# Deeper software pipelining of the attention heads and an earlier weight split in the relational loop, across the engines of a two-layer graph network kernel

A Trainium2 kernel in raw Bass, reviewed for correctness before it was run.

## The reference

~~~python
import numpy as np
import jax
import jax.numpy as jnp
def _softmax(x, axis=-1):
    return jax.nn.softmax(x, axis=axis)
def _gelu(x):
    return jax.nn.gelu(x, approximate=True)
def _silu(x):
    return jax.nn.silu(x)
def _sigmoid(x):
    return jax.nn.sigmoid(x)
def _layernorm(x, axis=-1, eps=1e-05):
    m = jnp.mean(x, axis=axis, keepdims=True)
    v = jnp.var(x, axis=axis, keepdims=True)
    return (x - m) / jnp.sqrt(v + eps)
def _scatter_add(tgt, idx, src, axis=0):
    return tgt.at[idx].add(src)
def _segment_sum(src, seg, n):
    return jax.ops.segment_sum(src, seg, n)
kernel_name = 'mk_gnn_resnorm_d2_gnn_r8_33d477'
def setup_inputs(seed: int=0):
    np.random.seed(seed)
    _w = jnp.asarray
    def _rec_inputs():
        import jax
        import jax.numpy as jnp
        _gk = jax.random.key(seed)
        x = -0.0005963 + 1.001 * jax.random.normal(jax.random.fold_in(_gk, 1), (384, 1024), jnp.float32)
        _s = jax.random.randint(jax.random.fold_in(_gk, 2), (3072,), 0, 384, jnp.int32)
        _d = jax.random.randint(jax.random.fold_in(_gk, 3), (3072,), 0, 384, jnp.int32)
        _loop = jnp.arange(384, dtype=jnp.int32)
        src = jnp.concatenate([_s, _d, _loop])
        dst = jnp.concatenate([_d, _s, _loop])
        _o = jnp.argsort(dst, stable=True)
        src = src[_o]
        dst = dst[_o]
        edge_type_5 = jax.random.randint(jax.random.fold_in(_gk, 12), (6528,), 0, 5, jnp.int32)
        edge_type_8 = jax.random.randint(jax.random.fold_in(_gk, 13), (6528,), 0, 8, jnp.int32)
        return (x, src, dst, edge_type_5, edge_type_8)
    x, src, dst, edge_type_5, edge_type_8 = _rec_inputs()
    def _L0_gnn_setup():
        import jax, jax.numpy as jnp
        import numpy as np
        N = 384
        E = 12288
        IN_F = 1024
        OUT_F = 1024
        H = 16
        D = OUT_F // H
        NUM_ETYPES = 4
        def _build_mask(edge_index, edge_type, edge_type_weights, dtype):
            src, dst = (edge_index[0], edge_index[1])
            w = jax.nn.softplus(edge_type_weights)
            mask = jnp.full((N, N), -jnp.inf, dtype=dtype)
            mask = mask.at[src, dst].set(w[edge_type - 1])
            diag = jnp.diagonal(mask)
            idx = jnp.arange(N)
            mask = mask.at[idx, idx].set(jnp.where(jnp.isneginf(diag), w[3], diag))
            return mask
        key = jax.random.key(seed)
        ks = jax.random.split(key, 20)
        p = lambda k, shape: jax.random.normal(k, shape, dtype=jnp.float32) * 0.02
        return {'x': jax.random.normal(ks[0], (N, IN_F), dtype=jnp.float32), 'edge_index': jax.random.randint(ks[1], (2, E), 0, N), 'edge_type': jax.random.randint(ks[2], (E,), 1, NUM_ETYPES + 1), 'edge_type_weights': jnp.ones((NUM_ETYPES,), jnp.float32) + 0.1 * jax.random.normal(ks[3], (NUM_ETYPES,), dtype=jnp.float32), 'wq': p(ks[4], (OUT_F, IN_F)), 'bq': p(ks[5], (OUT_F,)), 'wk': p(ks[6], (OUT_F, IN_F)), 'bk': p(ks[7], (OUT_F,)), 'wv': p(ks[8], (OUT_F, IN_F)), 'bv': p(ks[9], (OUT_F,)), 'wiq': p(ks[10], (OUT_F, OUT_F)), 'biq': p(ks[11], (OUT_F,)), 'wik': p(ks[12], (OUT_F, OUT_F)), 'bik': p(ks[13], (OUT_F,)), 'wiv': p(ks[14], (OUT_F, OUT_F)), 'biv': p(ks[15], (OUT_F,)), 'wo': p(ks[16], (OUT_F, OUT_F)), 'bo': p(ks[17], (OUT_F,))}
    _L0_gnn_all = _L0_gnn_setup()
    _L0_gnn_in = {k: v for k, v in _L0_gnn_all.items() if k in ('edge_type_weights', 'wq', 'bq', 'wk', 'bk', 'wv', 'bv', 'wiq', 'biq', 'wik', 'bik', 'wiv', 'biv', 'wo', 'bo')}
    del _L0_gnn_all
    def _L1_gnn_setup():
        import jax, jax.numpy as jnp
        import numpy as np
        N, D, R, E = (1250, 1024, 8, 10000)
        def _rgcn(x, edge_index, edge_type, weight, root, bias):
            src, dst = (edge_index[0], edge_index[1])
            msgs = x[src]
            out = x @ root + bias
            n = x.shape[0]
            for r in range(weight.shape[0]):
                mask = (edge_type == r).astype(x.dtype)
                sums = jax.ops.segment_sum(msgs * mask[:, None], dst, num_segments=n)
                cnt = jax.ops.segment_sum(mask, dst, num_segments=n)
                mean = sums / jnp.maximum(cnt, 1.0)[:, None]
                out = out + mean @ weight[r]
            return out
        key = jax.random.key(seed)
        ks = jax.random.split(key, 8)
        s = 1.0 / np.sqrt(D)
        x = jax.random.normal(ks[0], (N, D), dtype=jnp.float32)
        edge_index = jax.random.randint(ks[1], (2, E), 0, N, dtype=jnp.int64)
        edge_type = jax.random.randint(ks[2], (E,), 0, R, dtype=jnp.int64)
        weight = jax.random.normal(ks[3], (R, D, D), dtype=jnp.float32) * s
        root = jax.random.normal(ks[4], (D, D), dtype=jnp.float32) * s
        bias = jnp.zeros((D,), dtype=jnp.float32)
        w_gate = jax.random.normal(ks[5], (2 * D, D), dtype=jnp.float32) * (1.0 / np.sqrt(2 * D))
        b_gate = jnp.zeros((D,), dtype=jnp.float32)
        return {'x': x, 'edge_index': edge_index, 'edge_type': edge_type, 'weight': weight, 'root': root, 'bias': bias, 'w_gate': w_gate, 'b_gate': b_gate}
    _L1_gnn_all = _L1_gnn_setup()
    _L1_gnn_in = {k: v for k, v in _L1_gnn_all.items() if k in ('weight', 'root', 'bias', 'w_gate', 'b_gate')}
    del _L1_gnn_all
    return {'x': x, 'src': src, 'dst': dst, 'edge_type_5': edge_type_5, 'edge_type_8': edge_type_8, 'L0_gnn_edge_type_weights': _L0_gnn_in['edge_type_weights'], 'L0_gnn_wq': _L0_gnn_in['wq'], 'L0_gnn_bq': _L0_gnn_in['bq'], 'L0_gnn_wk': _L0_gnn_in['wk'], 'L0_gnn_bk': _L0_gnn_in['bk'], 'L0_gnn_wv': _L0_gnn_in['wv'], 'L0_gnn_bv': _L0_gnn_in['bv'], 'L0_gnn_wiq': _L0_gnn_in['wiq'], 'L0_gnn_biq': _L0_gnn_in['biq'], 'L0_gnn_wik': _L0_gnn_in['wik'], 'L0_gnn_bik': _L0_gnn_in['bik'], 'L0_gnn_wiv': _L0_gnn_in['wiv'], 'L0_gnn_biv': _L0_gnn_in['biv'], 'L0_gnn_wo': _L0_gnn_in['wo'], 'L0_gnn_bo': _L0_gnn_in['bo'], 'L1_gnn_weight': _L1_gnn_in['weight'], 'L1_gnn_root': _L1_gnn_in['root'], 'L1_gnn_bias': _L1_gnn_in['bias'], 'L1_gnn_w_gate': _L1_gnn_in['w_gate'], 'L1_gnn_b_gate': _L1_gnn_in['b_gate']}
def reference(x, src, dst, edge_type_5, edge_type_8, L0_gnn_edge_type_weights, L0_gnn_wq, L0_gnn_bq, L0_gnn_wk, L0_gnn_bk, L0_gnn_wv, L0_gnn_bv, L0_gnn_wiq, L0_gnn_biq, L0_gnn_wik, L0_gnn_bik, L0_gnn_wiv, L0_gnn_biv, L0_gnn_wo, L0_gnn_bo, L1_gnn_weight, L1_gnn_root, L1_gnn_bias, L1_gnn_w_gate, L1_gnn_b_gate):
    import jax
    import jax.numpy as jnp
    def _L0_gnn_ref(x, edge_index, edge_type, edge_type_weights, wq, bq, wk, bk, wv, bv, wiq, biq, wik, bik, wiv, biv, wo, bo):
        import jax, jax.numpy as jnp
        import numpy as np
        N = 384
        E = 12288
        IN_F = 1024
        OUT_F = 1024
        H = 16
        D = OUT_F // H
        NUM_ETYPES = 4
        def _build_mask(edge_index, edge_type, edge_type_weights, dtype):
            src, dst = (edge_index[0], edge_index[1])
            w = jax.nn.softplus(edge_type_weights)
            mask = jnp.full((N, N), -jnp.inf, dtype=dtype)
            mask = mask.at[src, dst].set(w[edge_type - 1])
            diag = jnp.diagonal(mask)
            idx = jnp.arange(N)
            mask = mask.at[idx, idx].set(jnp.where(jnp.isneginf(diag), w[3], diag))
            return mask
        q = x @ wq.T + bq
        k = x @ wk.T + bk
        v = x @ wv.T + bv
        q2 = (q @ wiq.T + biq).reshape(N, H, D).transpose(1, 0, 2)
        k2 = (k @ wik.T + bik).reshape(N, H, D).transpose(1, 0, 2)
        v2 = (v @ wiv.T + biv).reshape(N, H, D).transpose(1, 0, 2)
        mask = _build_mask(edge_index, edge_type, edge_type_weights, x.dtype)
        scale = 1.0 / np.sqrt(D).astype(np.float32)
        scores = jnp.einsum('hnd,hmd->hnm', q2, k2) * scale + mask[None]
        attn = jax.nn.softmax(scores, axis=-1)
        out = jnp.einsum('hnm,hmd->hnd', attn, v2)
        out = out.transpose(1, 0, 2).reshape(N, OUT_F)
        return out @ wo.T + bo
    def _L1_gnn_ref(x, edge_index, edge_type, weight, root, bias, w_gate, b_gate):
        import jax, jax.numpy as jnp
        import numpy as np
        N, D, R, E = (1250, 1024, 8, 10000)
        def _rgcn(x, edge_index, edge_type, weight, root, bias):
            src, dst = (edge_index[0], edge_index[1])
            msgs = x[src]
            out = x @ root + bias
            n = x.shape[0]
            for r in range(weight.shape[0]):
                mask = (edge_type == r).astype(x.dtype)
                sums = jax.ops.segment_sum(msgs * mask[:, None], dst, num_segments=n)
                cnt = jax.ops.segment_sum(mask, dst, num_segments=n)
                mean = sums / jnp.maximum(cnt, 1.0)[:, None]
                out = out + mean @ weight[r]
            return out
        u = _rgcn(x, edge_index, edge_type, weight, root, bias)
        z = jnp.concatenate([u, x], axis=1) @ w_gate + b_gate
        h = jnp.tanh(u) * z + x * (1.0 - z)
        return h
    edge_index = jnp.stack([src, dst])
    x = _layernorm(x + _L0_gnn_ref(x, edge_index, edge_type_5, L0_gnn_edge_type_weights, L0_gnn_wq, L0_gnn_bq, L0_gnn_wk, L0_gnn_bk, L0_gnn_wv, L0_gnn_bv, L0_gnn_wiq, L0_gnn_biq, L0_gnn_wik, L0_gnn_bik, L0_gnn_wiv, L0_gnn_biv, L0_gnn_wo, L0_gnn_bo), axis=-1)
    x = _layernorm(x + _L1_gnn_ref(x, edge_index, edge_type_8, L1_gnn_weight, L1_gnn_root, L1_gnn_bias, L1_gnn_w_gate, L1_gnn_b_gate), axis=-1)
    return x
_drawn_inputs = setup_inputs
def setup_inputs(seed=0):
    import zlib
    import numpy as np
    out = dict(_drawn_inputs(seed))
    spreads = {'L1_gnn_bias': (0.0, 0.1), 'L1_gnn_b_gate': (0.0, 0.1)}
    factors = {'L0_gnn_edge_type_weights': 7.133,
     'L0_gnn_wq': 4.044,
     'L0_gnn_bq': 8.0,
     'L0_gnn_wk': 4.031,
     'L0_gnn_bk': 8.0,
     'L0_gnn_bv': 4.884,
     'L0_gnn_wiq': 4.038,
     'L0_gnn_biq': 8.0,
     'L0_gnn_wik': 4.039,
     'L0_gnn_bik': 8.0,
     'L0_gnn_biv': 2.991}
    for name, (base, spread) in spreads.items():
        noise = np.random.default_rng([zlib.crc32(name.encode()), seed]).standard_normal(out[name].shape)
        drawn = base * np.exp(spread * noise) if base else spread * noise
        out[name] = jnp.asarray(drawn.astype(out[name].dtype))
    for name, factor in factors.items():
        out[name] = (out[name] * factor).astype(out[name].dtype)
    return out
~~~

## The kernel before

This version passed the check below.

Parts that the change does not touch are left out, as marked.

~~~python
import concourse.bass as bass
from concourse import mybir
from contextlib import ExitStack
F32 = mybir.dt.float32
F32R = mybir.dt.float32r
BF16 = mybir.dt.bfloat16
F16 = mybir.dt.float16
I32 = mybir.dt.int32
ALU = mybir.AluOpType
ACT = mybir.ActivationFunctionType
AX = mybir.AxisListType
P = 128
N = 384
NT = N // P
D = 1024
KT = D // P
H = 16
DH = D // H
E = 6528
EC = E // P
R = 8
EPS = 1e-5
HALF = 512
UNIT = KT * P
RING = 4
U_F1 = 0
U_F2 = 3 * KT
U_WO = 6 * KT
U_ROOT = 7 * KT
U_REL = 8 * KT
U_GX = U_REL + R * KT
U_GU = U_GX + KT
UNITS = U_GU + KT
OH = 3
HALVES = ((0, 27), (27, EC))
FIELD = 4096
FIELD_BITS = 12
ABSENT = -1e30
SCORE_SCALE = 1.0 / (DH ** 0.5)
def build(nc, x_nat, x_t, edges, keys_src, keys_dst, type_w, bias_f, bo, bias, b_gate, weights, out):
    ctx = ExitStack()
    with ctx:
# ... lines 43 to 45 left out
        def region(size):
            at = place[0]
            place[0] += (size + 31) // 32 * 32
            return at
        def sb(name, cols, dt, at=None, parts=P):
            size = cols * (2 if dt in (BF16, F16) else 4)
            if at is None:
                at = region(size)
            return nc.alloc_sbuf_tensor_at(name, [parts, cols], dt, offset=at)
# ... lines 55 to 57 left out
        ACTS = KT * N
# ... lines 59 to 70 left out
        logit = sb("logit", 2 * NT * N, F32, z1)
        prob = sb("prob", 2 * NT * N, F32, z1 + 2 * NT * N * 4)
        pt_hi = sb("pt_hi", 2 * NT * N, F32R, z1 + 4 * NT * N * 4)
        pt_lo = sb("pt_lo", 2 * NT * N, F32R, z1 + 6 * NT * N * 4)
# ... lines 75 to 120 left out
        C_SRC, C_DST, C_CODE, C_REL = (i * EC for i in range(4))
# ... lines 122 to 137 left out
        bank = [ctx.enter_context(nc.psum_tensor(f"bank{i}", [P, HALF], F32)) for i in range(8)]
        def sem(name):
            return ctx.enter_context(nc.semaphore(name))
        raw_loaded = [sem(f"raw_loaded{j}") for j in range(RING)]
        hi_split = sem("hi_split")
        lo_split = sem("lo_split")
        unit_done = sem("unit_done")
        x_loaded = sem("x_loaded")
        small_loaded = sem("small_loaded")
# ... lines 147 to 170 left out
        rsum = sem("rsum")
        prob_ready = sem("prob_ready")
        p_turned = sem("p_turned")
        pt_hi_made = sem("pt_hi_made")
# ... lines 175 to 215 left out
        def _(sp):
            sp.dma_start(xt_raw[:, :], x_t).then_inc(x_loaded, 16)
            for j in range(RING):
                sp.dma_start(raw[:, j * UNIT:(j + 1) * UNIT], weights[j]).then_inc(raw_loaded[j], 16)
            sp.dma_start(bias_col[:, :], bias_f).then_inc(small_loaded, 16)
            sp.dma_start(erow_i[:, :], edges).then_inc(small_loaded, 16)
# ... lines 222 to 224 left out
            def load(u, j):
                sp.wait_ge(lo_split, u - RING + 1)
                sp.dma_start(raw[:, j * UNIT:(j + 1) * UNIT],
                             weights[bass.ds(u, 1)].rearrange("a p n -> (a p) n")).then_inc(raw_loaded[j], 16)
            with sp.Fori(1, U_WO // RING + 1) as i:
                for j in range(RING):
# ... lines 231 to 234 left out
            sp.dma_start(row_bias[:, :], bo.partition_broadcast(P)).then_inc(bo_loaded, 16)
            with sp.Fori(U_WO // RING + 1, U_REL // RING) as i:
                for j in range(RING):
                    load(i * RING + j, j)
            sp.wait_ge(xb_made, 1)
            sp.dma_start(row_bias[:, :], bias.partition_broadcast(P)).then_inc(rb_loaded, 16)
            with sp.Fori(U_REL // RING, UNITS // RING) as i:
                for j in range(RING):
                    load(i * RING + j, j)
            sp.wait_ge(u_made, 2 * NT)
            sp.dma_start(row_bias[:, :], b_gate.partition_broadcast(P)).then_inc(bg_loaded, 16)
            for t in range(NT):
                sp.wait_ge(out_made, t + 1)
                sp.dma_start(out[t], result[:, t * D:(t + 1) * D]).then_inc(stored, 16)
            sp.wait_ge(stored, 16 * NT)
        @block.gpsimd
        def _(pool):
            g = nc.gpsimd
            g.memset(ident[:, :], 0.0).then_inc(const_made, 1)
            g.memset(ones[:, :], 1.0).then_inc(const_made, 1)
            g.memset(nhalf[:, :], -0.5).then_inc(const_made, 1)
            g.iota(iota_i[:, :], pattern=[[1, N]], base=0, channel_multiplier=0).then_inc(const_made, 1)
            g.iota(erow_s[:, 0:P], pattern=[[0, P]], base=CODE0, channel_multiplier=4).then_inc(const_made, 1)
            pool.wait_ge(const_made, 5)
            g.affine_select(out=ident[:, :], in_=ident[:, :], compare_op=ALU.not_equal, fill=1.0, base=0,
                            pattern=[[-1, P]], channel_multiplier=1).then_inc(const_made, 1)
            g.affine_select(out=later[:, :], in_=ones[:, :], compare_op=ALU.is_gt, fill=0.0, base=0,
                            pattern=[[1, P]], channel_multiplier=-1).then_inc(const_made, 1)
            def split_lo(u, j):
                pool.wait_ge(hi_split, u + 1)
                s = slice(j * UNIT, (j + 1) * UNIT)
                g.tensor_tensor(w_lo[:, s], raw[:, s], w_hi[:, s], ALU.subtract).then_inc(lo_split, 1)
            with pool.Fori(0, U_WO // RING + 1) as i:
                for j in range(RING):
                    split_lo(i * RING + j, j)
            for h in range(H):
                b = h % 2
                pool.wait_ge(rsum, h + 1)
                for t in range(NT):
                    s = slice((b * NT + t) * N, (b * NT + t + 1) * N)
                    r = sm[:, 12 * b + 9 + t:12 * b + 10 + t]
                    g.tensor_scalar(prob[:, s], prob[:, s], r, None, ALU.mult).then_inc(prob_ready, 1)
            with pool.Fori(U_WO // RING + 1, U_ROOT // RING) as i:
                for j in range(RING):
                    split_lo(i * RING + j, j)
            for j in range(RING):
                split_lo(U_ROOT + j, j)
            def inv_std(n):
                pool.wait_ge(var_made, n + 1)
                t = n % NT
                g.tensor_tensor(rstd[:, t:t + 1], vare[:, t:t + 1], nhalf[:, t:t + 1],
                                ALU.pow).then_inc(rstd_made, 1)
            for t in range(NT):
                inv_std(t)
            with pool.Fori(U_ROOT // RING + 1, UNITS // RING) as i:
                for j in range(RING):
                    split_lo(i * RING + j, j)
            for t in range(NT):
                inv_std(NT + t)
        @block.scalar
        def _(act):
            a = nc.scalar
            def split_hi(u, j, i):
                act.wait_ge(raw_loaded[j], 16 * (i + 1))
                s = slice(j * UNIT, (j + 1) * UNIT)
                a.activation(w_hi[:, s], raw[:, s], ACT.Copy).then_inc(hi_split, 1)
            def split_unit(u):
                if u < UNITS:
                    if u >= RING:
                        act.wait_ge(unit_done, u - RING + 1)
                    split_hi(u, u % RING, u // RING)
            act.wait_ge(x_loaded, 16)
            for c in range(2):
                s = slice(c * ACTS // 2, (c + 1) * ACTS // 2)
                a.activation(xt_hi[:, s], xt_raw[:, s], ACT.Copy).then_inc(x_hi, 1)
                if c == 0:
                    split_unit(0)
            for u in range(1, RING):
                split_unit(u)
            act.wait_ge(tw_dve, 1)
            a.activation(tw2[:, :], tw2[:, :], ACT.Exp).then_inc(tw_act, 1)
            act.wait_ge(tw_dve, 2)
            a.activation(tw2[:, :], tw2[:, :], ACT.Ln).then_inc(tw_act, 1)
            def split_next(first_round, j):
                act.wait_ge(raw_loaded[j % RING], (first_round + j // RING + 2) * 16)
                s = slice(j % RING * UNIT, (j % RING + 1) * UNIT)
                a.activation(w_hi[:, s], raw[:, s], ACT.Copy).then_inc(hi_split, 1)
            with act.Fori(0, 3) as i:
                for j in range(KT):
                    u = i * KT + j
                    act.wait_ge(unit_done, u + 1)
                    a.activation(t1_hi[:, bass.ds(u * N, N)], bank[j % RING][:, 0:N], ACT.Identity,
                                 bias=bias_col[:, bass.ds(u, 1)]).then_inc(f_hi, 1)
                    split_next(i * 2, j)
            with act.Fori(0, 2) as i:
                for j in range(KT):
                    u = i * KT + j
                    act.wait_ge(unit_done, u + U_F2 + 1)
                    a.activation(t2_hi[:, bass.ds(u * N, N)], bank[j % RING][:, 0:N], ACT.Identity,
                                 bias=bias_col[:, bass.ds(u + U_F2, 1)]).then_inc(f_hi, 1)
                    split_next(i * 2 + U_F2 // RING, j)
            for j in range(KT):
                u = U_F2 + 2 * KT + j
                act.wait_ge(unit_done, u + 1)
                if j == 0:
                    act.wait_ge(mask_made, 1)
                a.activation(v2t[:, j * N:(j + 1) * N], bank[j % RING][:, 0:N], ACT.Identity,
                             bias=bias_col[:, u:u + 1]).then_inc(v_ev, 1)
                split_unit(u + RING)
            for n in range(2 * NT):
                act.wait_ge(v_turned, n + 1)
                a.activation(v2_hi[:, n * HALF:(n + 1) * HALF], bank[4 + n % 4][:, :],
                             ACT.Copy).then_inc(v_hi, 1)
            def softmax(h):
                b = h % 2
                act.wait_ge(negmax, h + 1)
                if h >= 2:
                    act.wait_ge(p_turned, NT * (h - 1))
                for t in range(NT):
                    s = slice((b * NT + t) * N, (b * NT + t + 1) * N)
                    a.activation(prob[:, s], logit[:, s], ACT.Exp, scale=SCORE_SCALE,
                                 bias=sm[:, 12 * b + 3 + t:12 * b + 4 + t],
                                 accum_out=sm[:, 12 * b + 6 + t:12 * b + 7 + t]).then_inc(exp_done, 1)
            def take_pt(h):
                b = h % 2
                for m in range(NT):
                    act.wait_ge(p_turned, NT * h + m + 1)
                    if h >= 2 and m == 0:
                        act.wait_ge(pv_done, h - 1)
                    s = slice((b * NT + m) * N, (b * NT + m + 1) * N)
                    a.activation(pt_hi[:, s], bank[4 + m][:, 0:N], ACT.Copy).then_inc(pt_hi_made, 1)
            def take_o(h):
                act.wait_ge(pv_done, h + 1)
                q = slice(DH * (h % 2), DH * (h % 2) + DH)
                s = slice(h // 2 * N, (h // 2 + 1) * N)
                a.activation(o_hi[q, s], bank[7][q, 0:N], ACT.Copy).then_inc(o_hi_made, 1)
            for h in range(H + 1):
                if h < H:
                    softmax(h)
                if h >= 1:
                    take_pt(h - 1)
                    take_o(h - 1)
            for n in range(2 * 4):
                act.wait_ge(oh_used, OH + used_after(n))
                for t in range(NT):
                    m = n * NT + t
                    if m >= 2:
                        act.wait_ge(hist_decoded, m - 1)
                    a.activation(both_i[:, (m % 2) * N:(m % 2 + 1) * N], bank[(n % 2) * NT + t][:, 0:N],
                                 ACT.Copy).then_inc(hist_cast, 1)
            for u in range(U_WO + RING, U_ROOT + RING):
                split_unit(u)
            for k in range(KT):
                act.wait_ge(x1_turned, k + 1)
                a.activation(x1t_hi[:, k * N:(k + 1) * N], bank[6 + k % 2][:, 0:N],
                             ACT.Copy).then_inc(x1t_hi_made, 1)
            for r in range(R):
                if U_ROOT + RING + r < U_REL + RING:
                    split_unit(U_ROOT + RING + r)
                act.wait_ge(a_norm, r + 1)
                s = slice(r * NT * N, (r + 1) * NT * N)
                a.activation(a_hi[:, s], a_cnt[:, s], ACT.Copy).then_inc(a_hi_made, 1)
            act.wait_ge(a_ready, R)
            a.activation(x1h_hi[:, :], x1[:, :], ACT.Copy).then_inc(x1h_hi_made, 1)
            def take_mean(n, k):
                act.wait_ge(agg_done, n + 1)
                act.wait_ge(unit_done, n + (U_REL - 1))
                b = k % 2
                a.activation(mean_hi[:, b * N:(b + 1) * N], bank[6 + b][:, 0:N],
                             ACT.Copy).then_inc(mean_hi_made, 1)
            with act.Fori(0, R) as r:
                for k in range(KT):
                    n = r * KT + k
                    take_mean(n, k)
                    act.wait_ge(unit_done, n + (U_REL + 1))
                    split_next(r * 2 + U_REL // RING, k)
            for k in range(KT):
                act.wait_ge(u_turned, k + 1)
                a.activation(ut_hi[:, k * N:(k + 1) * N], bank[6 + k % 2][:, 0:N],
                             ACT.Copy).then_inc(ut_hi_made, 1)
            for t in range(NT):
                s = slice(t * D, (t + 1) * D)
                a.activation(gated[:, s], u_nat[:, s], ACT.Tanh).then_inc(tanh_made, 1)
                split_unit(U_GX + RING + t)
            for u in range(U_GX + RING + NT, UNITS):
                split_unit(u)
        @block.vector
        def _(v):
            d = nc.vector
            chained = [0]
            def after(ins):
                chained[0] += 1
                ins.then_inc(dve, 1)
                v.wait_ge(dve, chained[0])
            d.memset(dup_junk[:, :], 0.0).then_inc(f_lo, RING)
            d.memset(sm[:, :], 0.0).then_inc(oh_used, OH)
            d.memset(rstd[:, :], 0.0).then_inc(mean_ready, 1)
            for c in range(2):
                s = slice(c * ACTS // 2, (c + 1) * ACTS // 2)
                v.wait_ge(x_hi, c + 1)
                d.tensor_tensor(xt_lo[:, s], xt_raw[:, s], xt_hi[:, s], ALU.subtract).then_inc(x_ready, 1)
            v.wait_ge(small_loaded, 48)
            v.wait_ge(const_made, 5)
            d.tensor_copy(iota16[:, :], iota_i[:, :]).then_inc(rows_cast, 1)
            d.tensor_copy(erow_f[:, 0:2 * P], erow_i[:, 0:2 * P]).then_inc(rows_cast, 1)
            d.tensor_copy(erow_f[:, 3 * P:4 * P], erow_i[:, 3 * P:4 * P]).then_inc(rows_cast, 1)
            after(d.tensor_scalar(erow_s[:, P:2 * P], erow_i[:, 2 * P:3 * P], 3, None, ALU.add))
            after(d.tensor_scalar(erow_s[:, 2 * P:3 * P], erow_s[:, P:2 * P], 3, None, ALU.bitwise_and))
            after(d.tensor_tensor(erow_s[:, P:2 * P], erow_s[:, 2 * P:3 * P], erow_s[:, 0:P], ALU.add))
            d.tensor_scalar(erow_f[:, 2 * P:3 * P].bitcast(I32), erow_s[:, P:2 * P], 23, None,
                            ALU.logical_shift_left).then_inc(rows_cast, 1)
            after(d.tensor_scalar(tw3[:, :], tw[:, :], -1.0, None, ALU.mult))
            d.tensor_tensor(tw2[:, :], tw[:, :], tw3[:, :], ALU.min).then_inc(tw_dve, 1)
            v.wait_ge(tw_act, 1)
            d.tensor_scalar(tw2[:, :], tw2[:, :], 1.0, None, ALU.add).then_inc(tw_dve, 1)
            v.wait_ge(tw_act, 2)
            v.wait_ge(tw_dve, 2)
            after(d.tensor_scalar(tw3[:, :], tw[:, :], 0.0, None, ALU.max))
            after(d.tensor_tensor(tw3[:, :], tw3[:, :], tw2[:, :], ALU.add))
            after(d.tensor_scalar(tw[:, :], tw3[:, :], 1.0 / SCORE_SCALE, None, ALU.mult))
            v.wait_ge(cols_turned, 4)
            after(d.tensor_copy(cols[:, :], bank[7][:, 0:4 * EC]))
            after(d.scalar_tensor_tensor(key_col[:, :], cols[:, C_SRC:C_SRC + EC], float(N),
                                         cols[:, C_DST:C_DST + EC], ALU.mult, ALU.add))
            for p in range(R // 2):
                a_ = w_rel[:, p * EC:(p + 1) * EC]
                rel = cols[:, C_REL:C_REL + EC]
                after(d.tensor_scalar(a_, rel, float(2 * p + 1), float(FIELD), ALU.is_equal, ALU.mult))
                after(d.scalar_tensor_tensor(a_, rel, float(2 * p), a_, ALU.is_equal, ALU.add))
            v.wait_ge(keys_loaded, 32)
            after(d.scalar_tensor_tensor(key_row[:, :], key_src[:, :], float(N), key_dst[:, :],
                                         ALU.mult, ALU.add))
            def find_later(c):
                d.scalar_tensor_tensor(dup_junk[:, :], key_row[:, bass.ds(c * P, P)],
                                       key_col[:, bass.ds(c, 1)], later[:, :],
                                       ALU.is_equal, ALU.mult, accum_out=dup[:, bass.ds(c, 1)])\
                 .then_inc(dve, 1)
            chained0 = chained[0]
# ... lines 473 to 489 left out
            after(d.scalar_tensor_tensor(w_code[:, :], dup[:, :], 0.0, cols[:, C_CODE:C_CODE + EC],
                                         ALU.is_equal, ALU.mult))
            with v.Fori(0, 2) as i:
                for j in range(KT):
# ... lines 494 to 499 left out
            def one_hots(c, n, slot, w, w_at):
                v.wait_ge(oh_used, n + 1)
                s = slice(slot * N, (slot + 1) * N)
                d.tensor_scalar(src_oh[:, s], iota16[:, :], cols[:, bass.ds(c + C_SRC, 1)], None,
                                ALU.is_equal).then_inc(oh_ready, 1)
                d.tensor_scalar(dst_oh[:, s], iota16[:, :], cols[:, bass.ds(c + C_DST, 1)],
                                w[:, bass.ds(c + w_at, 1)], ALU.is_equal, ALU.mult).then_inc(oh_ready, 1)
            with v.Fori(0, EC // OH) as i:
                for j in range(OH):
                    one_hots(i * OH + j, i * OH + j, j, w_code, 0)
            v.wait_ge(oh_used, OH + EC)
            for t in range(NT):
                s = slice(t * N, (t + 1) * N)
                after(d.tensor_scalar(m_code[:, s], bank[4 + t][:, 0:N].bitcast(I32), 23, None,
                                      ALU.logical_shift_right))
            for t in range(NT):
                q = m_code[:, t * N + t * P:t * N + (t + 1) * P]
                after(d.scalar_tensor_tensor(q, ident[:, :], 3.0, q, ALU.mult, ALU.max))
            after(d.tensor_scalar(m_kind[:, :], m_code[:, :], 3, None, ALU.bitwise_and))
            after(d.tensor_scalar(mask[:, :], m_code[:, :], 0.0, ABSENT, ALU.is_equal, ALU.mult))
            for kind in range(4):
                after(d.tensor_scalar(m_part[:, :], m_kind[:, :], float(kind), tw[:, kind:kind + 1],
                                      ALU.is_equal, ALU.mult))
                ins = d.tensor_tensor(mask[:, :], mask[:, :], m_part[:, :], ALU.add)
                if kind < 3:
                    after(ins)
                else:
                    ins.then_inc(mask_made, 1)
            v.wait_ge(mask_made, 1)
            for n in range(2 * NT):
                s = slice(n * HALF, (n + 1) * HALF)
                v.wait_ge(v_hi, n + 1)
                d.tensor_tensor(v2_lo[:, s], bank[4 + n % 4][:, :], v2_hi[:, s],
                                ALU.subtract).then_inc(v_ready, 1)
            def logits(h):
                b = h % 2
                if h >= 2:
                    v.wait_ge(exp_done, NT * (h - 1))
                for t in range(NT):
                    m = h * NT + t
                    v.wait_ge(score_done, m + 1)
                    d.tensor_tensor_reduce(logit[:, (b * NT + t) * N:(b * NT + t + 1) * N],
                                           bank[m % 4][:, 0:N], mask[:, t * N:(t + 1) * N],
                                           1.0, ABSENT * 10, ALU.add, ALU.max,
                                           sm[:, 12 * b + t:12 * b + t + 1]).then_inc(logit_made, 1)
                v.wait_ge(logit_made, NT * (h + 1))
                d.tensor_scalar(sm[:, 12 * b + 3:12 * b + 6], sm[:, 12 * b:12 * b + 3], -SCORE_SCALE, None,
                                ALU.mult).then_inc(negmax, 1)
            def sums(h):
                b = h % 2
                v.wait_ge(exp_done, NT * (h + 1))
                d.reciprocal(sm[:, 12 * b + 9:12 * b + 12], sm[:, 12 * b + 6:12 * b + 9]).then_inc(rsum, 1)
            def take_pt_lo(h):
                b = h % 2
                for m in range(NT):
                    v.wait_ge(pt_hi_made, NT * h + m + 1)
                    s = slice((b * NT + m) * N, (b * NT + m + 1) * N)
                    d.tensor_tensor(pt_lo[:, s], bank[4 + m][:, 0:N], pt_hi[:, s],
                                    ALU.subtract).then_inc(pt_ready, 1)
            def take_o_lo(h):
                v.wait_ge(o_hi_made, h + 1)
                q = slice(DH * (h % 2), DH * (h % 2) + DH)
                s = slice(h // 2 * N, (h // 2 + 1) * N)
                d.tensor_tensor(o_lo[q, s], bank[7][q, 0:N], o_hi[q, s], ALU.subtract).then_inc(o_ready, 1)
            for h in range(H + 1):
                if h < H:
                    logits(h)
                    sums(h)
                if h >= 1:
                    take_pt_lo(h - 1)
                    take_o_lo(h - 1)
            decoded = [0]
            def decode(n):
                half, p = divmod(n, 4)
                for t in range(NT):
                    m = n * NT + t
                    v.wait_ge(hist_cast, m + 1)
                    both = both_i[:, (m % 2) * N:(m % 2 + 1) * N]
                    d.tensor_scalar(low_i[:, :], both, FIELD - 1, None, ALU.bitwise_and)\
                     .then_inc(dve, 1)
                    d.tensor_scalar(high_i[:, :], both, FIELD_BITS, None, ALU.logical_shift_right)\
                     .then_inc(hist_decoded, 1)
                    chained[0] += 1
                    v.wait_ge(dve, chained[0])
                    v.wait_ge(hist_decoded, m + 1)
                    for r, part in ((2 * p, low_i), (2 * p + 1, high_i)):
                        q = a_cnt[:, (r * NT + t) * N:(r * NT + t + 1) * N]
                        if half == 0:
                            ins = d.tensor_copy(q, part[:, :])
                        else:
                            ins = d.tensor_tensor(q, q, part[:, :], ALU.add)
                        after(ins)
            used = EC
            for n in range(8):
                half, p = divmod(n, 4)
                c0, c1 = HALVES[half]
                with v.Fori(0, (c1 - c0) // OH) as i:
                    for j in range(OH):
                        one_hots(i * OH + (c0 + j), i * OH + (used + j), j, w_rel, p * EC)
                used += c1 - c0
                if n >= 1:
                    decode(n - 1)
            decode(7)
            d.tensor_copy(dup_junk[:, 0:1], sm[:, 0:1]).then_inc(cnt_made, 1)
            v.wait_ge(xres_loaded, 16)
            v.wait_ge(bo_loaded, 16)
            for t in range(NT):
                ins = d.tensor_tensor(x1[:, t * D:(t + 1) * D], x1[:, t * D:(t + 1) * D], row_bias[:, :],
                                      ALU.add)
                after(ins)
            d.tensor_copy(dup_junk[:, 0:1], sm[:, 0:1]).then_inc(xb_made, 1)
            def norm_stats(n, t, src):
# ... lines 612 to 615 left out
                after(d.bn_aggr(mv[:, 2 * t:2 * t + 2], stats[:, 12 * t:12 * t + 12]))
                d.tensor_scalar(vare[:, t:t + 1], mv[:, 2 * t + 1:2 * t + 2], EPS, None,
                                ALU.add).then_inc(var_made, 1)
            v.wait_ge(unit_done, U_ROOT)
            for t in range(NT):
                for half in range(2):
# ... lines 622 to 626 left out
            for t in range(NT):
                v.wait_ge(rstd_made, t + 1)
                s = slice(t * D, (t + 1) * D)
                d.tensor_scalar(x1[:, s], x1[:, s], mv[:, 2 * t:2 * t + 1], rstd[:, t:t + 1],
                                ALU.subtract, ALU.mult).then_inc(x1_made, 1)
            for k in range(KT):
                v.wait_ge(x1t_hi_made, k + 1)
# ... lines 634 to 636 left out
            def normalise(r):
                rc = rcount[:, (r % 2) * N:(r % 2 + 1) * N]
                v.wait_ge(cnt_summed, r + 1)
                after(d.tensor_scalar(rc, bank[6 + r % 2][:, 0:N], 1.0, None, ALU.max))
                after(d.reciprocal(rc, rc))
                for t in range(NT):
                    q = a_cnt[:, (r * NT + t) * N:(r * NT + t + 1) * N]
                    ins = d.tensor_tensor(q, q, rc, ALU.mult)
                    if t < NT - 1:
                        after(ins)
# ... lines 647 to 665 left out
            v.wait_ge(rb_loaded, 16)
            v.wait_ge(unit_done, U_GX)
            for n in range(2 * NT):
                s = slice(n * HALF, (n + 1) * HALF)
# ... lines 670 to 677 left out
            for t in range(NT):
                s = slice(t * D, (t + 1) * D)
                v.wait_ge(tanh_made, t + 1)
                after(d.tensor_tensor(gated[:, s], gated[:, s], x1[:, s], ALU.subtract))
                after(d.tensor_tensor(fixed[:, s], gated[:, s], row_bias[:, :], ALU.mult))
                after(d.scalar_tensor_tensor(fixed[:, s], x1[:, s], 2.0, fixed[:, s], ALU.mult, ALU.add))
            for t in range(NT):
                v.wait_ge(z_summed, t + 1)
                for half in range(2):
                    s = slice(t * D + half * HALF, t * D + (half + 1) * HALF)
                    after(d.tensor_tensor(result[:, s], bank[2 * t + half][:, :], gated[:, s], ALU.mult))
                s = slice(t * D, (t + 1) * D)
                after(d.tensor_tensor(result[:, s], result[:, s], fixed[:, s], ALU.add))
                norm_stats(NT, t, result)
                v.wait_ge(rstd_made, NT + t + 1)
                d.tensor_scalar(result[:, s], result[:, s], mv[:, 2 * t:2 * t + 1], rstd[:, t:t + 1],
                                ALU.subtract, ALU.mult).then_inc(out_made, 1)
        @block.tensor
        def _(pe):
# ... lines 697 to 702 left out
            def f_unit(u, j, src_hi, src_lo, at):
                pe.wait_ge(lo_split, u + 1)
                for k in range(KT):
                    w = slice((j % RING) * UNIT + k * P, (j % RING) * UNIT + (k + 1) * P)
                    m = bass.ds(at + k * N, N)
                    last = three(bank[j % RING][:, 0:N], w_hi[:, w], w_lo[:, w], src_hi[:, m], src_lo[:, m],
                                 k == 0, k == KT - 1)
                last.then_inc(unit_done, 1)
            pe.wait_ge(f_lo, 1)
            f_unit(0, 0, xt_hi, xt_lo, 0)
# ... lines 713 to 757 left out
                for q in range(4):
                    o = half * 4 + q
                    last = nc.tensor.transpose(bank[4 + n % 4][:, q * P:(q + 1) * P],
                                               v2t[:, o * N + t * P:o * N + (t + 1) * P], ident[:, :])
                last.then_inc(v_turned, 1)
            pe.wait_ge(v_ready, 2 * NT)
            def scores(h):
                q = slice(DH * (h % 2), DH * (h % 2) + DH)
                for t in range(NT):
                    m = h * NT + t
                    if m >= 4:
                        pe.wait_ge(logit_made, m - 3)
                    n0 = h // 2 * N
                    sq = slice(n0 + t * P, n0 + (t + 1) * P)
                    sk = slice(ACTS + n0, ACTS + n0 + N)
                    three(bank[m % 4][:, 0:N], t2_hi[q, sq], t2_lo[q, sq], t2_hi[q, sk], t2_lo[q, sk],
                          True, True).then_inc(score_done, 1)
            def turn_p(h):
                b = h % 2
                for m in range(NT):
                    if h >= 1:
                        pe.wait_ge(pt_ready, NT * (h - 1) + m + 1)
                    for t in range(NT):
                        pe.wait_ge(prob_ready, NT * h + t + 1)
                        s0 = (b * NT + t) * N + m * P
                        last = nc.tensor.transpose(bank[4 + m][:, t * P:(t + 1) * P],
                                                   prob[:, s0:s0 + P], ident[:, :])
                    last.then_inc(p_turned, 1)
            def weigh_v(h):
                b = h % 2
                if h >= 1:
                    pe.wait_ge(o_ready, h)
                for m in range(NT):
                    pe.wait_ge(pt_ready, NT * h + m + 1)
                    sv = slice(m * D + h // 2 * P, m * D + (h // 2 + 1) * P)
                    s = slice((b * NT + m) * N, (b * NT + m + 1) * N)
                    last = three(bank[7][:, 0:N], v2_hi[:, sv], v2_lo[:, sv], pt_hi[:, s], pt_lo[:, s],
                                 m == 0, m == NT - 1)
                last.then_inc(pv_done, 1)
            for h in range(H + 1):
                if h < H:
                    scores(h)
                if h >= 1:
                    turn_p(h - 1)
                    weigh_v(h - 1)
            used = EC
            pe.wait_ge(logit_made, NT * H)
            pe.wait_ge(pt_ready, NT * H)
            for n in range(8):
                c0, c1 = HALVES[n // 4]
                if n >= 2:
                    pe.wait_ge(hist_cast, NT * (n - 1))
                histogram(c0, c1, used, tuple((n % 2) * NT + t for t in range(NT)))
                used += c1 - c0
            def n_unit(u, l_hi, l_lo, at, step, start, stop, wait_bank=None):
                pe.wait_ge(lo_split, u + 1)
                w0 = (u % RING) * UNIT if isinstance(u, int) else None
                return n_body(w0, l_hi, l_lo, at, start, stop, wait_bank)
            def n_body(w0, l_hi, l_lo, at, start, stop, wait_bank=None, each=None):
                for t in range(NT):
                    if wait_bank:
                        wait_bank(t)
                    s = slice(at + t * P, at + (t + 1) * P)
                    for half in range(2):
                        w = slice(w0 + half * HALF, w0 + (half + 1) * HALF)
                        last = three(bank[2 * t + half][:, :], l_hi[:, s], l_lo[:, s], w_hi[:, w],
                                     w_lo[:, w], start, stop)
                    if each is not None and t < NT - 1:
                        last.then_inc(each, 1)
                return last
            pe.wait_ge(o_ready, H)
            pe.wait_ge(hist_cast, NT * 8)
            for k in range(KT):
                n_unit(U_WO + k, o_hi, o_lo, k * N, 0, k == 0, k == KT - 1).then_inc(unit_done, 1)
            pe.wait_ge(x1_made, NT)
            for k in range(KT):
                if k >= 2:
                    pe.wait_ge(x1t_ready, k - 1)
                for t in range(NT):
                    last = nc.tensor.transpose(bank[6 + k % 2][:, t * P:(t + 1) * P],
                                               x1[:, t * D + k * P:t * D + (k + 1) * P], ident[:, :])
                last.then_inc(x1_turned, 1)
            pe.wait_ge(cnt_made, 1)
            def count(r):
# ... lines 842 to 850 left out
            for k in range(KT):
                n_unit(U_ROOT + k, x1t_hi, x1t_lo, k * N, 0, k == 0, False).then_inc(unit_done, 1)
                if k + 2 < R:
                    count(k + 2)
# ... lines 855 to 863 left out
            def weigh_mean(n, k, stop):
                pe.wait_ge(mean_ready, n + 2)
                pe.wait_ge(lo_split, n + (U_REL + 1))
                n_body((k % RING) * UNIT, mean_hi, mean_lo, (k % 2) * N, False, stop).then_inc(unit_done, 1)
            def first_aggregate():
                for s_ in range(NT):
# ... lines 870 to 884 left out
            for k in range(KT):
                n_unit(U_GX + k, x1t_hi, x1t_lo, k * N, 0, k == 0, False,
                       (lambda t: pe.wait_ge(u_made, 2 * t + 2)) if k == 0 else None).then_inc(unit_done, 1)
                if k == 0:
                    for kk in range(KT):
# ... lines 890 to 897 left out
            for k in range(KT):
                pe.wait_ge(lo_split, U_GU + k + 1)
                last = n_body((k % RING) * UNIT, ut_hi, ut_lo, k * N, False, k == KT - 1, None,
                              z_summed if k == KT - 1 else None)
                last.then_inc(unit_done if k < KT - 1 else z_summed, 1)
def kernel(**inputs):
    import numpy as np
# ... lines 905 to 932 left out
    args = [nc.dram_tensor(k, v.shape, mybir.dt.from_np(v.dtype), kind="ExternalInput").ap()
            for k, v in arrays.items()]
    out = nc.dram_tensor("out_dram", (nt, p, d), mybir.dt.float32, kind="ExternalOutput").ap()
# ... lines 936 to 939 left out
~~~

## The change

The change aims to shorten stalls between engines in two phases. In attention, the product with V and its evacuation move one head later on TensorE, ScalarE and VectorE, so that transposes and softmax of one head overlap the weighting of the head before. In the relational phase, ScalarE splits each weight unit one step earlier in its loop, so that it no longer waits for the current unit's matmuls before it takes the next mean. The normalisation of the probabilities on GpSimd is also written as a two-operation `tensor_scalar` with a second factor of 1.0.

~~~diff
--- before.py
+++ after.py
@@ -272,9 +272,9 @@
                 pool.wait_ge(rsum, h + 1)
                 for t in range(NT):
                     s = slice((b * NT + t) * N, (b * NT + t + 1) * N)
                     r = sm[:, 12 * b + 9 + t:12 * b + 10 + t]
-                    g.tensor_scalar(prob[:, s], prob[:, s], r, None, ALU.mult).then_inc(prob_ready, 1)
+                    g.tensor_scalar(prob[:, s], prob[:, s], r, 1.0, ALU.mult, ALU.mult).then_inc(prob_ready, 1)
             with pool.Fori(U_WO // RING + 1, U_ROOT // RING) as i:
                 for j in range(RING):
                     split_lo(i * RING + j, j)
             for j in range(RING):
@@ -314,10 +314,10 @@
             act.wait_ge(tw_dve, 1)
             a.activation(tw2[:, :], tw2[:, :], ACT.Exp).then_inc(tw_act, 1)
             act.wait_ge(tw_dve, 2)
             a.activation(tw2[:, :], tw2[:, :], ACT.Ln).then_inc(tw_act, 1)
-            def split_next(first_round, j):
-                act.wait_ge(raw_loaded[j % RING], (first_round + j // RING + 2) * 16)
+            def split_next(first_round, j, lead=0):
+                act.wait_ge(raw_loaded[j % RING], (first_round + (j - lead) // RING + 2) * 16)
                 s = slice(j % RING * UNIT, (j % RING + 1) * UNIT)
                 a.activation(w_hi[:, s], raw[:, s], ACT.Copy).then_inc(hi_split, 1)
             with act.Fori(0, 3) as i:
                 for j in range(KT):
@@ -367,14 +367,15 @@
                 act.wait_ge(pv_done, h + 1)
                 q = slice(DH * (h % 2), DH * (h % 2) + DH)
                 s = slice(h // 2 * N, (h // 2 + 1) * N)
                 a.activation(o_hi[q, s], bank[7][q, 0:N], ACT.Copy).then_inc(o_hi_made, 1)
-            for h in range(H + 1):
+            for h in range(H + 2):
                 if h < H:
                     softmax(h)
-                if h >= 1:
+                if 1 <= h <= H:
                     take_pt(h - 1)
-                    take_o(h - 1)
+                if h >= 2:
+                    take_o(h - 2)
             for n in range(2 * 4):
                 act.wait_ge(oh_used, OH + used_after(n))
                 for t in range(NT):
                     m = n * NT + t
@@ -388,9 +389,9 @@
                 act.wait_ge(x1_turned, k + 1)
                 a.activation(x1t_hi[:, k * N:(k + 1) * N], bank[6 + k % 2][:, 0:N],
                              ACT.Copy).then_inc(x1t_hi_made, 1)
             for r in range(R):
-                if U_ROOT + RING + r < U_REL + RING:
+                if U_ROOT + RING + r < U_REL + RING - 1:
                     split_unit(U_ROOT + RING + r)
                 act.wait_ge(a_norm, r + 1)
                 s = slice(r * NT * N, (r + 1) * NT * N)
                 a.activation(a_hi[:, s], a_cnt[:, s], ACT.Copy).then_inc(a_hi_made, 1)
@@ -405,10 +406,11 @@
             with act.Fori(0, R) as r:
                 for k in range(KT):
                     n = r * KT + k
                     take_mean(n, k)
-                    act.wait_ge(unit_done, n + (U_REL + 1))
-                    split_next(r * 2 + U_REL // RING, k)
+                    split_next(r * 2 + U_REL // RING, k + RING - 1, RING)
+            act.wait_ge(unit_done, U_GX)
+            split_unit(U_GX + RING - 1)
             for k in range(KT):
                 act.wait_ge(u_turned, k + 1)
                 a.activation(ut_hi[:, k * N:(k + 1) * N], bank[6 + k % 2][:, 0:N],
                              ACT.Copy).then_inc(ut_hi_made, 1)
@@ -560,15 +562,17 @@
                 v.wait_ge(o_hi_made, h + 1)
                 q = slice(DH * (h % 2), DH * (h % 2) + DH)
                 s = slice(h // 2 * N, (h // 2 + 1) * N)
                 d.tensor_tensor(o_lo[q, s], bank[7][q, 0:N], o_hi[q, s], ALU.subtract).then_inc(o_ready, 1)
-            for h in range(H + 1):
+            for h in range(H + 2):
                 if h < H:
                     logits(h)
+                if h >= 2:
+                    take_o_lo(h - 2)
+                if h < H:
                     sums(h)
-                if h >= 1:
+                if 1 <= h <= H:
                     take_pt_lo(h - 1)
-                    take_o_lo(h - 1)
             decoded = [0]
             def decode(n):
                 half, p = divmod(n, 4)
                 for t in range(NT):
@@ -793,14 +797,15 @@
                     s = slice((b * NT + m) * N, (b * NT + m + 1) * N)
                     last = three(bank[7][:, 0:N], v2_hi[:, sv], v2_lo[:, sv], pt_hi[:, s], pt_lo[:, s],
                                  m == 0, m == NT - 1)
                 last.then_inc(pv_done, 1)
-            for h in range(H + 1):
+            for h in range(H + 2):
                 if h < H:
                     scores(h)
-                if h >= 1:
+                if h >= 2:
+                    weigh_v(h - 2)
+                if 1 <= h <= H:
                     turn_p(h - 1)
-                    weigh_v(h - 1)
             used = EC
             pe.wait_ge(logit_made, NT * H)
             pe.wait_ge(pt_ready, NT * H)
             for n in range(8):
~~~

## The check

The check is the build for the chip, then a run in the instruction-level simulator with its race detector on. The run must end, and the outputs must be finite and agree with the reference within bounds. The ways it can end:

A. it passes
B. a data race: two accesses to the same memory (SBUF, PSUM or DRAM) that nothing orders, a PSUM bank conflict among them
C. a semaphore race: a wait that different increments can meet, or an increment or clear that is not ordered with a wait and can change what the wait sees
D. deadlock or hang: instructions wait on each other for ever, whether the build finds the cycle, the simulator stops, or the run times out
E. NaN or inf turns up in an output or on the way
F. wrong values: finite, but they differ from the reference by more than the check allows
G. a read of memory that was never written or still holds another tile's data, or an access out of bounds
H. the build refuses the kernel: no space, an operand or instruction that the hardware rules do not allow, or a check of the builder such as low-precision accumulation
I. the chip stops the program with an error

## The review, before the run

**Attention order.** At step h, TensorE runs `scores(h)`, `weigh_v(h - 2)`, `turn_p(h - 1)`. ScalarE runs softmax(h), take_pt(h-1), take_o(h-2). VectorE runs logits(h), take_o_lo(h-2), sums(h), take_pt_lo(h-1).

- `weigh_v(h-2)` needs `pt_ready` 3(h-2)+m+1 and `o_ready` h-2. VectorE supplies both in step h-1.
- `turn_p(h-1)` needs `prob_ready`, which follows `rsum` h from step h-1.
- VectorE blocks on `o_hi_made` h-1 before `sums(h)`. ScalarE reaches take_o(h-2) after take_pt(h-1), and neither needs `sums(h)`. There is no cycle.

**Attention buffers.**

- `pt_hi` and `pt_lo`, two slots: take_pt(h) still waits `pv_done` h-1, so weigh_v(h-2) has finished with the slot.
- Banks 4 to 6: `turn_p` waits `pt_ready` for the previous head.
- Bank 7: `weigh_v(h)` waits `o_ready` h.
- `prob`: softmax(h) waits `p_turned` 3(h-1).
- `sm`: the same chain orders the sums and reciprocals.
- Drain: `range(H + 2)` gives 16 calls of each stage. VectorE and ScalarE still end after head 15's product, so later reuse of these regions is ordered as before. The histogram uses banks 0 to 5 only.

**GpSimd scale.** A second multiply by 1.0 leaves the values unchanged.

**Relational loop: slots and raw counts.** The constants are U_ROOT=56, U_REL=64, U_GX=128. The preamble now splits units 60 to 66. At trip n=8r+k, `split_next(r * 2 + U_REL // RING, k + RING - 1, RING)` splits unit 67+n into slot (k+3)%4.

The raw wait is 18+2r+(k-1)//4 rounds. Unit 67+n needs 17+2r+(k+3)//4, which is the same number. At k=0 the floor gives 17, correct for unit 67. The last trip splits 130, and `split_unit(U_GX + RING - 1)` splits 131. No unit is lost or doubled.

**Relational loop: reuse of `w_hi` and `w_lo`.** This is the place that deserves the least trust. Unit 67+n overwrites the slot of unit 63+n. `split_unit` states the rule: `act.wait_ge(unit_done, u - RING + 1)`, which here is 64+n.

The loop's own `act.wait_ge(unit_done, n + (U_REL + 1))` is deleted. What remains is in `take_mean`: `act.wait_ge(unit_done, n + (U_REL - 1))`, that is 63+n. It was sized for the two `mean_hi` buffers and proves only that unit 62+n is done. It is one short.

`agg_done` could close the gap only if aggregate n followed `weigh_mean(n-1)` on TensorE. That loop is not shown. A separate `first_aggregate`, two mean buffers, the priming increment of `mean_ready` and the wait `mean_ready, n + 2` all point to aggregate n+1 being issued before `weigh_mean(n)`. The Trainium skill (TensorE: Matmul & The Clock Gate) says matmuls complete in program order, so `agg_done` n+1 then covers `weigh_mean(n-2)` at most.

With numbers, at n=0 the root units precede the first aggregate, so slot 3 is free. At n=1, ScalarE needs `agg_done` 2 and `unit_done` 64, and the root phase already gives 64. It then writes unit 68 into slot 0 of `w_hi`. `weigh_mean(0)`, unit 64, reads slot 0 and is issued just after aggregate 1.

`raw_loaded` does not help: SP's load of unit 68 waits only `lo_split` 65, which GpSimd raises without any matmul of unit 64 finishing. GpSimd then overwrites `w_lo` slot 0 on `hi_split` alone, so it has the same hole. The pattern repeats on later trips.

`weigh_mean` is 6 groups of `three(...)` matmuls with 512 columns each. One `activation` for the mean is short beside that, so the overlap is likely to be real in time as well as unordered.

**Other outcomes.** The register expressions add a negative constant, as `u - RING + 1` already did. No semaphore gets a new incrementing engine. No read precedes its first write. If the race went unreported, the relation sums would use mixed weights.

A 5%, B 87%, C 1%, D 2%, E 0.5%, F 3%, G 0.5%, H 1%, I 0%

Forecast: B

## The result

The version failed with a data race.

~~~text
RaceCondition: Single-core race (core 0)
WRITE(w_hi_50) without proper synchronization with prior op READ(w_hi_50) which is PE instruction #2746, but this WRITE is only synchronized with PE instructions through #2731.
Prior Instruction I-6134 :  PE Matmult out=[dt.float32@bank4_set:[[512, 128], [1, 512]]] in=[dt.float32r@w_hi_50_set:[[4096, 128], [1, 512]], dt.float32r@mean_lo_81_set+256:[[768, 128], [1, 128]]] start_tensor_calc=False stop_tensor_calc=False tile_size=(128, 128) tile_position=(0, 0) 
Current Instruction I-1213 : ACT Activation wait:S[raw_loaded0]>=R[Activation_tmp_1210] out=[dt.float32r@w_hi_50_set:[[4096, 128], [1, 1024]]] in=[dt.float32@raw_49_set:[[4096, 128], [1, 1024]], 0, 1, 0] func=ActivationFunctionType.Copy  update:S[hi_split]++1
~~~

## The repair

A later version passed the same check. Against the failing version:

~~~diff
--- before.py
+++ after.py
@@ -401,18 +401,19 @@
                 act.wait_ge(agg_done, n + 1)
                 act.wait_ge(unit_done, n + (U_REL - 1))
                 b = k % 2
                 a.activation(mean_hi[:, b * N:(b + 1) * N], bank[6 + b][:, 0:N],
                              ACT.Copy).then_inc(mean_hi_made, 1)
             with act.Fori(0, R) as r:
                 for k in range(KT):
                     n = r * KT + k
                     take_mean(n, k)
+                    act.wait_ge(unit_done, n + U_REL)
                     split_next(r * 2 + U_REL // RING, k + RING - 1, RING)
             act.wait_ge(unit_done, U_GX)
             split_unit(U_GX + RING - 1)
             for k in range(KT):
                 act.wait_ge(u_turned, k + 1)
                 a.activation(ut_hi[:, k * N:(k + 1) * N], bank[6 + k % 2][:, 0:N],
                              ACT.Copy).then_inc(ut_hi_made, 1)
             for t in range(NT):
                 s = slice(t * D, (t + 1) * D)
~~~

## Why

**The fault.** The change moves ScalarE's weight split one unit earlier in the relational loop. It also deletes the wait that protected the slot being overwritten.

Before the change, trip n = 8r + k split unit 68+n, whose slot had held unit 64+n. The line `act.wait_ge(unit_done, n + (U_REL + 1))` waited for 65+n increments, which means unit 64+n was done. The pair was exact.

After the change, trip n splits unit 67+n through `split_next(r * 2 + U_REL // RING, k + RING - 1, RING)`. Its slot held unit 63+n, so the split needs `unit_done` at 64+n. The old wait should have gone down by one with the unit. Instead it was removed.

The only `unit_done` wait left in the trip is in `take_mean`, `act.wait_ge(unit_done, n + (U_REL - 1))`. That is 63+n and proves unit 62+n done. It guards the two-slot `mean_hi` and is one short for `w_hi`. `raw_loaded` orders the split after the load only, and that load waits for `lo_split`, not for matmuls.

**The tool's message.** The writer is an ACT copy from `raw` into columns 0 to 1023 of `w_hi`, waiting on `raw_loaded0`, so it is slot 0. In this loop (k+3) % 4 is 0 for k = 1 or 5.

The reader is a PE matmul with `w_hi` columns 0 to 511 (slot 0, half 0), `mean_lo` at +256 (slot 0, t = 2) and bank 4 (2t + half with half 0). Slot 0 of both buffers means k = 0 or 4. So the reader is one trip index behind the writer, as in `weigh_mean(0)` on unit 64 against the write of unit 68 at n = 1. The message does not settle which relation it was.

The write is ordered through PE #2731 and the read is #2746, 15 later. The group t = 2, half 0 is the fifth of six. If each `three` is three matmuls and #2731 ends the aggregate that ScalarE waited for, the fifteenth matmul is that group's last. This fits an aggregate issued just before the previous `weigh_mean`. The body of `three` and that part of the PE loop are not printed, so it stays a fit.

**The repair.** The single added line is `act.wait_ge(unit_done, n + U_REL)`, placed between `take_mean` and `split_next`. It is 64+n, exactly the completion of unit 63+n. `n_body` returns its last matmul and `unit_done` is raised on it, so all reads of the slot are finished.

The line also cures the matching hole for `w_lo`. GpSimd's `split_lo` waits on `hi_split`, which now follows the new wait. The printed report names one race, on `w_hi`, and none on `w_lo`.

It is a cure, not a silencing: it supplies the missing order. It cannot block itself, because unit 63+n uses weights split four trips earlier (in the preamble for n below 4) and, for n of 1 or more, a mean taken one trip earlier; unit 63 is a root unit and uses no mean. It is also one unit weaker than the deleted wait, so the earlier split keeps its lead.

**Not involved.** The attention reordering, the two-operation `tensor_scalar` with 1.0, the preamble bound `U_REL + RING - 1` and the tail `split_unit(U_GX + RING - 1)` are unchanged in the version that passed. The tail's explicit wait on `U_GX` repeats what `split_unit` already waits for: 131 - 4 + 1 = 128.

## On a chip

Yes, it could do harm: ScalarE could replace weights in `w_hi` while TensorE still reads them, and the relation sums would be silently wrong. The Trainium skill (Trainium Architecture — The Big Picture) says engines run in parallel, are synchronised only through semaphores, and that unsynchronised access to the same memory is a real hazard. Whether the two overlap in time on a device was not run.

## The review in hindsight

The forecast was right, and so was the place it trusted least. The deciding step was to compute the required wait for the new unit from the kernel's own rule, `act.wait_ge(unit_done, u - RING + 1)`, giving 64+n, and to set it against the 63+n left in `take_mean`.

It then asked whether `agg_done` or `raw_loaded` could supply the missing step, rather than stopping at the off-by-one. With the TensorE loop not printed, it inferred from `first_aggregate`, the two mean buffers and `mean_ready, n + 2` that an aggregate runs ahead of the previous `weigh_mean`. The tool's reader and writer, slot 0 against slot 0 and one trip apart, match its example of unit 64 read while unit 68 is written.

It also saw that `w_lo` shares the hole. No real flaw in the argument shows.

## What to carry to other kernels

When a producer in a ring of buffers is moved one step earlier, recompute the wait for the slot's old occupant: unit u in a ring of 4 needs unit u - 4 complete. Move that wait with the unit instead of deleting it.
A wait on the same semaphore that stays nearby may have been sized for another buffer, so compare the two thresholds as numbers. A semaphore that says new data has been loaded does not by itself say that another engine has finished reading the old data.
